# Modulated layer norm, multi-head attention and top-2 mixture of experts

A Trainium2 kernel in raw Bass, and a series of changes to it. Each change is traced through the code, then its result is given.

The kernel runs a software pipeline over batches: the sync, scalar and vector engines walk `for step in range(-AHEAD, B + 4)`, the last two with eight `j` slots per step, and different stages of different batches share a step. The vector engine takes layer norm statistics, q and k are split into three bf16 parts held in `parts`, the first two cast by the scalar engine, and DMAs stack these parts into `qs` and `kd`, which are rings of three batches. The tensor engine forms scores, weighted values, projections and router logits through PSUM. Afterwards tokens are gathered, run through expert tiles in a ring of three, scattered and combined. Ordering between engines and DMA queues, and between a write and a later read on one engine, comes from explicit counting semaphores such as `stack_in`, `ln1_steps` and `veps_ok`.

## The inputs

The reference program's inputs, by name, type and shape:

~~~text
L0_attn_x: float32 [8, 256, 128]
L0_attn_wq: float32 [128, 128]
L0_attn_bq: float32 [128]
L0_attn_wk: float32 [128, 128]
L0_attn_bk: float32 [128]
L0_attn_wv: float32 [128, 128]
L0_attn_bv: float32 [128]
L0_attn_wo: float32 [128, 128]
L0_attn_bo: float32 [128]
L0_ffn_gate: float32 [128, 8]
L0_ffn_experts_w1: float32 [8, 128, 512]
L0_ffn_experts_w2: float32 [8, 512, 128]
L0_ffn_experts_w3: float32 [8, 128, 512]
L0_c: float32 [8, 128]
L0_wmod: float32 [128, 768]
~~~

## The kernel

This version passes the check below. Parts that the changes do not touch are left out, as marked.

~~~python
from contextlib import ExitStack
import numpy as np
import concourse.bass as bass
from concourse import mybir
P = 128
ALU = mybir.AluOpType
ACT = mybir.ActivationFunctionType
AX = mybir.AxisListType
F32 = mybir.dt.float32
BF16 = mybir.dt.bfloat16
I32 = mybir.dt.int32
U32 = mybir.dt.uint32
H2 = 2
D = 8
NPAIR = 8
QP = (0, 0, 0, 1, 1, 2)
KP = (0, 1, 2, 0, 1, 0)
NSLOT = len(QP)
HROWS = NSLOT * D
SROWS = H2 * HROWS
RING = 3
VRING = 4
AHEAD = 2
VCOL = 32
PRING = 8
MASKED = -1e30
EPS = 1e-5
ONE_PAIR = 1.0 + 127 / 2.0 ** 16
def first(v):
    return isinstance(v, int) and v == 0
def adaln_attention_moe(nc, x, wq, bq, wk, bk, wv, bv, wo, bo, gate, w1, w2, w3, c, wmod, out):
    B, L, C = x.shape
    NT = B * L // P
    E, _, I = w1.shape
    NC = I // P
    NTOK = B * L
    TOPK = 2
    NTILE = (TOPK * NTOK - E) // P + E
    TRING = 3
    ROUND = 1.5 * 2.0 ** 23
    assert L == 2 * P and C == P and NTILE % TRING == 0
    with ExitStack() as ctx:
        def sb(name, shape, dt=F32):
            return ctx.enter_context(nc.sbuf_tensor(name, shape, dt))
        def sem(name):
            return ctx.enter_context(nc.semaphore(name))
        mod_d = nc.dram_tensor("mod_d", [B, 5 * P], F32, kind="Internal").ap()
        h2_d = nc.dram_tensor("h2_d", [B * L, C], F32, kind="Internal").ap()
        y_d = nc.dram_tensor("y_d", [TOPK * NTOK + NTILE * P, C], F32, kind="Internal").ap()
# ... lines 50 to 98 left out
        qkf = sb("qkf", [P, 2, L])
        parts = sb("parts", [P, 2, 2, 3, L], BF16)
        resid = sb("resid", [P, 2, L])
        qs = sb("qs", [P, RING, NPAIR, L], BF16)
        kd = sb("kd", [P, RING, H2, NPAIR, L], BF16)
        vx = sb("vx", [P, VRING, 2, NPAIR, H2, VCOL])
# ... lines 105 to 129 left out
        wraw = start[:, 6 * C:8 * C].rearrange("p (w c) -> p w c", c=C)
        routing = qs[:].rearrange("p r q t -> p (r q t)")
        used_routing = [0]
        def routing_buf(dt, *dims):
            n = int(np.prod(dims)) * (2 if dt == F32 else 1)
            v = routing[:, used_routing[0]:used_routing[0] + n]
            used_routing[0] += n
            v = v.bitcast(dt) if dt == F32 else v
            names = " ".join("abc"[:len(dims)])
            return v.rearrange(f"p ({names}) -> p {names}", **{k: d for k, d in zip("abc", dims)})
# ... lines 140 to 147 left out
        def moe_buf(n):
            v = moe[:, used_moe[0]:used_moe[0] + n]
            used_moe[0] += n
            return v
# ... lines 152 to 163 left out
        psA = ctx.enter_context(nc.psum_tensor("psA", [P, 2, 2, 512], F32))
        psB = ctx.enter_context(nc.psum_tensor("psB", [P, 2, 512], F32))
        psO = ctx.enter_context(nc.psum_tensor("psO", [P, 2, L], F32))
        psM = ctx.enter_context(nc.psum_tensor("psM", [P, 512], F32))
# ... lines 168 to 170 left out
        def stack_words(r):
            return kd[:, r].rearrange("p h q t -> p h (q t)").bitcast(F32)
        def late(b):
            return psA[:, 0, 0, :] if b == B - 1 else psM
        gathered = [sem(f"gathered{r}") for r in range(TRING)]
        scattered = [sem(f"scattered{r}") for r in range(TRING)]
        s = {n: sem(n) for n in (
            "moe_w route_const iota_steps picks_ready rank_ps pos_steps sel_ready rhs0_ready rhs1_ready lhs_ready inv_ps idx_ready te_ready wt_steps wt_exp "
            "xsT_first xsT_ps xsT_ready g_ps u_ps silu_ready hid_ready w1_ready w3_ready w2_ready y_ps y_ready "
            "y_in0 y_in1 y_in2 y_in3 y0_scaled comb_ready out_ready0 out_ready1 out_ready2 out_ready3 out_stored "
            "x_in0 x_in1 x_in2 c_in wmod_in0 wmod_in1 w_in wv_in wo_in consts masks zero_ready pair_ready cT_ps e_c silu_c silu_steps modT_ps modrow_ps modT_ok mod_steps mod_stored wqk_ok "
            "ln1_steps veps_ok rstd_ok stack_const0 stack_const1 vx_zero vx_ones "
            "xn_ready xnT_ps hT_ready qk_ps qkf_ready part_cast part1_cast resid_ready part2_ready v_ps v_ready "
            "scoresA rowmax half_max mT_ps mT_ready emin_ready m_in0 m_in1 "
            "scoresB exped masked pv o_ready oT_ps pad_ready den_steps normed aT_ps aT_ready op_ps t1_ready xg_ready x1_ready "
            "ln2_steps rs2_ready xn2_ready h2m_ready h2_ready h2T_ps h2T_ready lg_ps lg_ready top_ready h2_stored0 h2_stored1"
        ).split()}
        mod_in = [sem(f"mod_in{b}") for b in range(B)]
        stack_in = [sem(f"stack_in{i}") for i in range(RING)]
        block = ctx.enter_context(nc.Block())
        tok = lambda ap: ap.rearrange("b (t p) c -> p (b t) c", p=P)
        rounds = NTILE // TRING - 1
        NMOVES = (1 + H2) * NSLOT
        @block.sync
        def _(sp):
            def load_x(i, lo, hi):
                sp.dma_start(x_sb[:, lo:hi, :], tok(x)[:, lo:hi, :]).then_inc(s[f"x_in{i}"], 16)
            load_x(0, 0, 2)
            sp.dma_start(wraw[:, 0, :], wq).then_inc(s["w_in"], 16)
            sp.dma_start(wraw[:, 1, :], wk).then_inc(s["w_in"], 16)
            for i, bias in enumerate((bq, bk)):
                for h in range(H2):
                    sp.dma_start(bqk[64 * h:64 * h + 64, i:i + 1],
                                 bias.rearrange("(p h d o) -> h d p o", p=NPAIR, h=H2, o=1)[h],
                                 allow_slow_non_contiguous=True).then_inc(s["w_in"], 16)
            sp.dma_start(wv_sb[:], wv).then_inc(s["wv_in"], 16)
            for kt in range(2):
                sp.dma_start(bv_sb[:, kt], bv.partition_broadcast(P)).then_inc(s["wv_in"], 16)
            load_x(1, 2, 6)
            load_x(2, 6, NT)
            sp.dma_start(wo_sb[:], wo).then_inc(s["wo_in"], 16)
            sp.dma_start(gate_sb[:], gate).then_inc(s["wo_in"], 16)
            def move_part(b, part):
                r = b % RING
                sp.wait_ge(s[("part_cast", "part1_cast", "part2_ready")[part]], b + 1)
                if part == 0 and b == 0:
                    sp.wait_ge(s["stack_const0"], 1)
                elif part == 0 and b < RING:
                    sp.wait_ge(s["stack_const1"], b)
                if part == 0 and b >= RING:
                    sp.wait_ge(s["scoresB"], 16 * (b - RING + 1))
                for slot in range(NSLOT):
                    if QP[slot] == part and b >= 1:
                        sp.dma_start(qs[16 * slot:16 * slot + 16, r], parts[:, b % 2, 0, part, :]).then_inc(stack_in[r], 16)
                    if KP[slot] == part:
                        for h in range(H2):
                            lo = 16 * slot + D * h
                            sp.dma_start(kd[lo:lo + D, r, h], parts[64 * h:64 * h + 64, b % 2, 1, part, :]).then_inc(stack_in[r], 16)
            def move_parts(b):
                for part in range(3):
                    move_part(b, part)
            def load_experts(e):
                for w_sb, w in ((w1_sb, w1), (w3_sb, w3)):
                    sp.dma_start(w_sb[:, e:e + 2], w[e:e + 2].rearrange("e c i -> c e i")).then_inc(s["moe_w"], 16)
                sp.dma_start(w2_sb[:, e:e + 2].rearrange("p e k c -> p (e k) c"),
                             w2[e:e + 2].rearrange("e (k p) c -> p (e k) c", p=P)).then_inc(s["moe_w"], 16)
            def store_mod_rows():
                sp.wait_ge(s["mod_steps"], 7)
                sp.dma_start(mod_d, modrow[:, 0:5, :].rearrange("b r c -> b (r c)")).then_inc(s["mod_stored"], 16)
            def broadcast_mod_rows(b):
                sp.wait_ge(s["mod_stored"], 16)
                sp.dma_start(mod_sb[:, b].rearrange("p r c -> p (r c)"), mod_d[b].partition_broadcast(P)).then_inc(mod_in[b], 16)
            for step in range(-AHEAD, B + 4):
                if step == 0:
                    store_mod_rows()
                if RING <= step + AHEAD - 1 < B:
                    move_parts(step + AHEAD - 1)
                if 0 <= step + AHEAD < RING:
                    move_parts(step + AHEAD)
                if 2 <= step < 2 + E // 2:
                    load_experts(2 * (step - 2))
                if 0 <= step < B:
                    broadcast_mod_rows(step)
                if 0 <= step - 3 < B:
                    a = step - 3
                    sp.wait_ge(s["h2_ready"], a + 1)
                    sp.dma_start(h2_d.rearrange("(b t p) c -> b p t c", t=2, p=P)[a], h2[:, a % 2]).then_inc(s[f"h2_stored{a % 2}"], 16)
            for i in range(2):
                sp.wait_ge(s[f"h2_stored{i}"], 16 * (B // 2))
            for r in range(TRING):
                sp.wait_ge(scattered[r], 16 * (NTILE // TRING))
            n = NT // 4
            y_t = y_d[0:TOPK * NTOK].rearrange("(k t p) c -> p k t c", k=TOPK, p=P)
            for i in range(4):
                for k in range(TOPK):
                    sp.dma_start(y01[:, k, n * i:n * i + n], y_t[:, k, n * i:n * i + n]).then_inc(s[f"y_in{i}"], 16)
            for i in range(4):
                sp.wait_ge(s[f"out_ready{i}"], 1)
                sp.dma_start(tok(out)[:, n * i:n * i + n], outb[:, n * i:n * i + n]).then_inc(s["out_stored"], 16)
            sp.wait_ge(s["out_stored"], 64)
        @block.scalar
        def _(act):
            act.dma_start(c_sb[:], c).then_inc(s["c_in"], 16)
            act.dma_start(wmod_sb[:, 0:2 * C], wmod[:, 0:2 * C]).then_inc(s["wmod_in0"], 16)
            act.wait_ge(s["cT_ps"], 1)
            nc.scalar.activation(cT[:, 1, :], psM[:, 0:B], ACT.Exp, scale=-1.0).then_inc(s["e_c"], 1)
            act.dma_start(wmod_sb[:, 2 * C:6 * C], wmod[:, 2 * C:6 * C]).then_inc(s["wmod_in1"], 16)
            act.dma_start(bo8[:], bo.partition_broadcast(B)).then_inc(s["wmod_in1"], 16)
            def fill_vx(r):
                v = vx[:, r].rearrange("p k q h c -> p (k q h c)")
                nc.scalar.copy(v, zero_f[:].broadcast_to([P, v.shape[1]])).then_inc(s["vx_zero"], 1)
            act.wait_ge(s["pair_ready"], 1)
            nc.scalar.copy(stack_words(0), one_pair[:].rearrange("p (h o) -> p h o", o=1).broadcast_to([P, H2, NPAIR * L // 2])).then_inc(s["stack_const0"], 1)
            act.wait_ge(s["zero_ready"], 1)
            fill_vx(0)
            def modulate(b):
                act.wait_ge(s["xnT_ps"], b + 1)
                if b == 0:
                    act.wait_ge(s["modT_ok"], 2)
                if b >= 1:
                    act.wait_ge(s["v_ps"], b)
                nc.scalar.activation(hT[:], psM[:, 0:L], ACT.Identity, scale=modT[:, 1, b:b + 1],
                                     bias=modT[:, 0, b:b + 1]).then_inc(s["hT_ready"], 1)
            def qk_copy(b):
                act.wait_ge(s["qk_ps"], b + 1)
                if b == 0:
                    act.wait_ge(s["wqk_ok"], 3)
                if b >= 1:
                    act.wait_ge(s["resid_ready"], b)
                nc.scalar.activation(qkf[:, 0, :], psM[:, 0:L], ACT.Identity, bias=bqk[:, 2:3],
                                     scale=float(D) ** -0.5).then_inc(s["qkf_ready"], 1)
                nc.scalar.activation(qkf[:, 1, :], psM[:, L:2 * L], ACT.Identity,
                                     bias=bqk[:, 1:2]).then_inc(s["qkf_ready"], 1)
            def cast_part(b):
                act.wait_ge(s["qkf_ready"], 2 * b + 2)
                if b >= 2:
                    act.wait_ge(stack_in[(b - 2) % RING], NMOVES * 16 * ((b - 2) // RING + 1))
                nc.scalar.copy(parts[:, b % 2, :, 0, :], qkf[:]).then_inc(s["part_cast"], 1)
            def cast_part1(b):
                act.wait_ge(s["resid_ready"], b + 1)
                nc.scalar.copy(parts[:, b % 2, :, 1, :], resid[:]).then_inc(s["part1_cast"], 1)
            def move_q_first(part):
                act.wait_ge(s[("part_cast", "part1_cast", "part2_ready")[part]], 1)
                if part == 0:
                    act.wait_ge(s["stack_const0"], 1)
                for slot in range(NSLOT):
                    if QP[slot] == part:
                        act.dma_start(qs[16 * slot:16 * slot + 16, 0], parts[:, 0, 0, part, :]).then_inc(stack_in[0], 16)
            def m_copy(b, half):
                act.wait_ge(s["mT_ps"], 2 * b + half + 1)
                if b >= 2:
                    act.wait_ge(s[f"m_in{half}"], 16 * (b - 1))
                nc.scalar.copy(mT[:, b % 2, half, :], psM[0:8, 0:P].bitcast(BF16)).then_inc(s["mT_ready"], 1)
                act.wait_ge(s["mT_ready"], 2 * b + half + 1)
                if b >= RING:
                    act.wait_ge(s["scoresB"], 16 * (b - RING + 1))
                act.dma_start(qs[SROWS:SROWS + H2, b % RING, 4 * half:4 * half + 4, :],
                              mT[:, b % 2, half, :]).then_inc(s[f"m_in{half}"], 16)
                if b >= 3:
                    act.wait_ge(s["pad_ready"], b - 2)
                nc.scalar.activation(emin[:, b % 3, half], negmb[:, b % 2, half], ACT.Exp).then_inc(s["emin_ready"], 1)
            def exps(b, j):
                n = NPAIR * b + j
                if n == 0:
                    act.wait_ge(s["wqk_ok"], 2)
                    act.wait_ge(s["modrow_ps"], 1)
                for kt in range(2):
                    act.wait_ge(s["scoresB"], 2 * n + kt + 1)
                    if n >= PRING and j % 4 == 0:
                        act.wait_ge(s["pv"], 4 * (n // 4 - 1))
                    nc.scalar.activation(probs[:, kt, n % PRING], psB[:, kt, :].rearrange("p (h q) -> p h q", h=H2),
                                         ACT.Exp).then_inc(s["exped"], 1)
            def o_copy(b):
                act.wait_ge(s["pv"], 8 * (b + 1))
                if b >= 1:
                    act.wait_ge(s["oT_ps"], b)
                nc.scalar.copy(oS[:], psO[:]).then_inc(s["o_ready"], 1)
            def aT_copy(b):
                act.wait_ge(s["aT_ps"], b + 1)
                if b >= 1:
                    act.wait_ge(s["op_ps"], b)
                nc.scalar.copy(aT[:], late(b)[:, 0:L]).then_inc(s["aT_ready"], 1)
            def h2T_copy(b):
                act.wait_ge(s["h2T_ps"], b + 1)
                if b >= 1:
                    act.wait_ge(s["lg_ps"], b)
                nc.scalar.copy(h2T[:], late(b)[:, 0:L]).then_inc(s["h2T_ready"], 1)
            for step in range(-AHEAD, B + 4):
                has = lambda b: 0 <= b < B
                for j in range(NPAIR):
                    if j == 0 and has(step - 4):
                        h2T_copy(step - 4)
                    if j == 0 and has(step + AHEAD):
                        modulate(step + AHEAD)
                    if step == -AHEAD and j == 1:
                        fill_vx(1)
                        fill_vx(2)
                    if step == -AHEAD and j == 5:
                        fill_vx(3)
                    if j == 2 and has(step - 1):
                        m_copy(step - 1, 1)
                    if j == 3 and has(step + AHEAD):
                        qk_copy(step + AHEAD)
                    if j == 4 and has(step + AHEAD):
                        cast_part(step + AHEAD)
                    if j == (4 if step == -AHEAD else 6) and has(step + AHEAD):
                        cast_part1(step + AHEAD)
                    if j == 4 and step == -AHEAD:
                        for part in range(3):
                            move_q_first(part)
                    if j == 5 and has(step):
                        m_copy(step, 0)
                    if j == 7 and has(step - 2):
                        aT_copy(step - 2)
                    if has(step - 1):
                        exps(step - 1, j)
                    if j == 3 and has(step - 2):
                        o_copy(step - 2)
            act.wait_ge(s["sel_ready"], 1)
            nc.scalar.activation(inv_rhs[:, 0], inv_sel[:], ACT.Copy, scale=iota_p[:, 0:1]).then_inc(s["rhs0_ready"], 1)
            act.wait_ge(s["wt_steps"], 1)
            nc.scalar.activation(wts[:, 1, :], wts[:, 0, :], ACT.Exp).then_inc(s["wt_exp"], 1)
            def silu(m, r):
                act.wait_ge(s["g_ps"], m + 1)
                nc.scalar.activation(gate_act[:, r], psG[r], ACT.Silu).then_inc(s["silu_ready"], 1)
            def y_copy(n, r, turn):
                act.wait_ge(s["y_ps"], n + 1)
                if not first(turn):
                    act.wait_ge(scattered[r], 16 * turn)
                nc.scalar.copy(ys[:, r], psY).then_inc(s["y_ready"], 1)
            def w3_copy(n, r):
                e = act.value_load(tile_e[0:1, bass.ds(n, 1)], min_val=0, max_val=E - 1)
                nc.scalar.copy(w3_t[:, r], w3_sb[:, bass.ds(e, 1), :].rearrange("c o i -> c (o i)")).then_inc(s["w3_ready"], 1)
            def xsT_copy(n, r):
                act.wait_ge(*((s["xsT_first"], 1) if first(n) else (s["xsT_ps"], n)))
                nc.scalar.copy(xsT[:, r], psX).then_inc(s["xsT_ready"], 1)
            act.wait_ge(s["te_ready"], 1)
            act.wait_ge(s["moe_w"], 16 * 3 * (E // 2))
            act.wait_ge(s["lhs_ready"], 2 * NT)
            w3_copy(0, 0)
            xsT_copy(0, 0)
            w3_copy(1, 1)
            xsT_copy(1, 1)
            silu(0, 0)
            def three_tiles(it):
                for r in range(TRING):
                    n = it * TRING + r
                    if not first(n):
                        act.wait_ge(s["u_ps"], n)
                    w3_copy(n + 2, (r + 2) % TRING)
                    silu(n + 1, (r + 1) % TRING)
                    xsT_copy(n + 2, (r + 2) % TRING)
                    y_copy(n, r, it)
            for it in range(rounds):
                three_tiles(it)
            act.wait_ge(s["u_ps"], rounds * TRING)
            w3_copy(NTILE - 1, 2)
            for r in range(TRING):
                if r < TRING - 1:
                    silu(rounds * TRING + r + 1, r + 1)
                if r < TRING - 2:
                    xsT_copy(rounds * TRING + r + 2, r + 2)
# ... lines 433 to 439 left out
        def _(pool):
# ... lines 441 to 459 left out
            def ln1_rstd(b):
                pool.wait_ge(s["veps_ok"], b + 1)
                nc.gpsimd.tensor_tensor(rstd[:, 2 * b:2 * b + 2], veps[:, 2 * b:2 * b + 2], neghalf[:, 0:2],
                                        ALU.pow).then_inc(s["rstd_ok"], 1)
# ... lines 464 to 477 left out
            def part2(b):
                pool.wait_ge(s["part1_cast"], b + 1)
                nc.gpsimd.tensor_tensor(parts[:, b % 2, :, 2, :], resid[:], parts[:, b % 2, :, 1, :], ALU.subtract).then_inc(s["part2_ready"], 1)
            def pad_term(b):
                pool.wait_ge(s["emin_ready"], 2 * b + 2)
# ... lines 483 to 491 left out
            def xg(b):
                for t in range(2):
                    v = x_sb[:, 2 * b + t, :]
                    last = nc.gpsimd.tensor_tensor(v, v, mod_sb[:, b, 4, :], ALU.add)
                last.then_inc(s["xg_ready"], 1)
            def x1_sum(b):
                pool.wait_ge(s["t1_ready"], 2 * b + 2)
                pool.wait_ge(s["xg_ready"], b + 1)
                nc.gpsimd.tensor_tensor(x_sb[:, 2 * b:2 * b + 2, :], t1[:], x_sb[:, 2 * b:2 * b + 2, :],
                                        ALU.add).then_inc(s["x1_ready"], 1)
            def ln2_rstd(b):
                pool.wait_ge(s["ln2_steps"], 3 * b + 3)
                nc.gpsimd.tensor_tensor(rs2[:], ve2[:], neghalf[:, 0:2], ALU.pow).then_inc(s["rs2_ready"], 1)
            def h2_scale(b):
                pool.wait_ge(s["xn2_ready"], 2 * b + 2)
                if b >= 1:
                    pool.wait_ge(s["h2_ready"], b)
                for t in range(2):
                    nc.gpsimd.tensor_tensor(h2m[:, t], xn2[:, t], mod_sb[:, b, 2, :], ALU.mult).then_inc(s["h2m_ready"], 1)
# ... lines 511 to 563 left out
            def gather(n):
                r = n % TRING
                pool.indirect_dma_start(xs[:, r], None, h2_d, bass.IndirectOffsetOnAxis(ap=gat_idx[:, n:n + 1], axis=0)).then_inc(gathered[r], 16)
            def scatter(n):
                r = n % TRING
                pool.wait_ge(s["y_ready"], n + 1)
                pool.indirect_dma_start(y_d, bass.IndirectOffsetOnAxis(ap=sca_idx[:, n:n + 1], axis=0), ys[:, r], None).then_inc(scattered[r], 16)
# ... lines 571 to 584 left out
        def _(dve):
            def ln1_stats(b):
                if b in (0, 1, 3):
                    dve.wait_ge(s[f"x_in{min(b, 2)}"], 16)
                for i in range(2 * b, 2 * b + 2):
                    last = nc.vector.bn_stats(stats[:, i, :], x_sb[:, i, :])
                last.then_inc(s["ln1_steps"], 1)
                dve.wait_ge(s["ln1_steps"], 2 * b + 1)
                for i in range(2 * b, 2 * b + 2):
                    last = nc.vector.bn_aggr(mv[:, i, :], stats[:, i, :])
                last.then_inc(s["ln1_steps"], 1)
                dve.wait_ge(s["ln1_steps"], 2 * b + 2)
                nc.vector.tensor_scalar(veps[:, 2 * b:2 * b + 2], mv[:, 2 * b:2 * b + 2, 1], EPS, None,
                                        ALU.add).then_inc(s["veps_ok"], 1)
            def normalise(b):
# ... lines 600 to 606 left out
                last.then_inc(s["xn_ready"], 1)
            ln1_stats(0)
            dve.wait_ge(s["e_c"], 1)
            nc.vector.tensor_scalar(cT[:, 0, :], cT[:, 1, :], 1.0, None, ALU.add).then_inc(s["silu_steps"], 1)
# ... lines 611 to 642 left out
            def residual(b):
                dve.wait_ge(s["part_cast"], b + 1)
                if b >= 1:
                    dve.wait_ge(s["part2_ready"], b)
                nc.vector.tensor_tensor(resid[:], qkf[:], parts[:, b % 2, :, 0, :], ALU.subtract).then_inc(s["resid_ready"], 1)
            def part2_first(b):
                dve.wait_ge(s["part1_cast"], b + 1)
                nc.vector.tensor_tensor(parts[:, b % 2, :, 2, :], resid[:], parts[:, b % 2, :, 1, :], ALU.subtract).then_inc(s["part2_ready"], 1)
            def values(b):
                dve.wait_ge(s["v_ps"], b + 1)
                if b == 0:
                    dve.wait_ge(s["wv_in"], 48)
                if b < VRING:
                    dve.wait_ge(s["vx_zero"], b + 1)
                if b >= VRING:
                    dve.wait_ge(s["pv"], 8 * (b - VRING + 1))
                for par in range(H2):
                    last = nc.vector.tensor_tensor(
                        vx[:, b % VRING].rearrange("p k q h c -> p (k q) h c")[:, :, par, D * par:D * par + D],
                        psM[:, 0:2 * C].rearrange("p (q h d) -> p q h d", h=H2, d=D)[:, :, par, :],
                        bv_sb[:].rearrange("p k (q h d) -> p (k q) h d", h=H2, d=D)[:, :, par, :], ALU.add)
                last.then_inc(s["v_ready"], 1)
            def row_max(b, j):
                n = NPAIR * b + j
                dve.wait_ge(s["scoresA"], n + 1)
                if j == 0 and b >= 2:
                    dve.wait_ge(s["half_max"], 2 * (b - 1))
                nc.vector.tensor_reduce(negm[:, b % 2, :, :, j],
                                        psA[:, n % 2].rearrange("p q (h k) -> p q h k", h=H2),
                                        AX.X, ALU.max, negate=True).then_inc(s["rowmax"], 1)
            def half_max(b, half):
                dve.wait_ge(s["rowmax"], NPAIR * b + 4 * half + 4)
                if b >= 2:
                    dve.wait_ge(s["mT_ps"], 2 * (b - 2) + half + 1)
                    dve.wait_ge(s["emin_ready"], 2 * (b - 2) + half + 1)
                nc.vector.tensor_scalar(negmb[:, b % 2, half], negm[:, b % 2, :, :, 4 * half:4 * half + 4],
                                        0.0, None, ALU.min).then_inc(s["half_max"], 1)
# ... lines 680 to 695 left out
            def gate_attn(b):
                dve.wait_ge(mod_in[b], 16)
                dve.wait_ge(s["op_ps"], b + 1)
                if b >= 1:
                    dve.wait_ge(s["x1_ready"], b)
                nc.vector.tensor_tensor(t1[:], late(b)[:, 0:2 * C].rearrange("p (t c) -> p t c", c=C),
                                        mod_sb[:, b, 0:1, :].broadcast_to([P, 2, C]), ALU.mult).then_inc(s["t1_ready"], 2)
            def x1_last(b):
                dve.wait_ge(s["t1_ready"], 2 * b + 2)
                dve.wait_ge(s["xg_ready"], b + 1)
                v = x_sb[:, 2 * b:2 * b + 2, :]
                nc.vector.tensor_tensor(v, t1[:], v, ALU.add).then_inc(s["x1_ready"], 1)
# ... lines 708 to 726 left out
                    dve.wait_ge(s["rs2_ready"], b)
                nc.vector.tensor_scalar(ve2[:], mv2[:, :, 1], EPS, None, ALU.add).then_inc(s["ln2_steps"], 1)
            def ln2_normalise(b):
                dve.wait_ge(s["rs2_ready"], b + 1)
                if b >= 1:
                    dve.wait_ge(s["h2m_ready"], 2 * b)
                for t in range(2):
                    nc.vector.tensor_scalar(xn2[:, t], x_sb[:, 2 * b + t, :], mv2[:, t, 0:1], rs2[:, t:t + 1],
                                            ALU.subtract, ALU.mult).then_inc(s["xn2_ready"], 1)
            def top2(b):
                dve.wait_ge(s["lg_ps"], b + 1)
                nc.vector.tensor_copy(lg[:, 2 * b:2 * b + 2, :],
                                      late(b)[:, 0:16].rearrange("p (t e) -> p t e", e=8)).then_inc(s["lg_ready"], 1)
                dve.wait_ge(s["lg_ready"], b + 1)
                for t in range(2 * b, 2 * b + 2):
                    last = nc.vector.max(top[:, t, :], lg[:, t, :])
                    last.then_inc(s["top_ready"], 1)
                dve.wait_ge(s["top_ready"], 4 * b + 2)
                for t in range(2 * b, 2 * b + 2):
                    nc.vector.max_index(topi[:, t, :], top[:, t, :], lg[:, t, :]).then_inc(s["top_ready"], 1)
                dve.wait_ge(s["top_ready"], 4 * b + 4)
                tt = slice(2 * b, 2 * b + 2)
                nc.vector.tensor_copy(topf[:, tt], topi[:, tt, 0:TOPK]).then_inc(s["picks_ready"], 1)
                dve.wait_ge(s["picks_ready"], 6 * b + 1)
                if b == 0:
                    dve.wait_ge(s["route_const"], 10)
                for k in range(TOPK):
                    nc.vector.tensor_tensor(pick[:, k, tt], iota_e[:].rearrange("p (o e) -> p o e", o=1).broadcast_to([P, 2, E]),
                                            topf[:, tt, k:k + 1].broadcast_to([P, 2, E]), ALU.is_equal).then_inc(s["picks_ready"], 1)
                dve.wait_ge(s["picks_ready"], 6 * b + 3)
                nc.vector.tensor_tensor(used[:, tt], pick[:, 0, tt], pick[:, 1, tt], ALU.add).then_inc(s["picks_ready"], 1)
                dve.wait_ge(s["picks_ready"], 6 * b + 4)
                for i in range(2):
                    nc.vector.tensor_tensor(before[:, 2 * b + i + 1], before[:, 2 * b + i], used[:, 2 * b + i],
                                            ALU.add).then_inc(s["picks_ready"], 1)
                    dve.wait_ge(s["picks_ready"], 6 * b + 5 + i)
            for step in range(-AHEAD, B + 4):
                if step == -1:
                    mod_rows()
                has = lambda b: 0 <= b < B
                for j in range(NPAIR):
                    if j == 1 and has(step - 3):
                        gate_attn(step - 3)
                    if j == 1 and step - 3 == B - 1:
                        x1_last(step - 3)
                    if j == 7 and has(step - 4):
                        top2(step - 4)
                    if j == 3 and has(step - 3):
                        ln2_stats(step - 3)
                    if j == 4 and step == -AHEAD:
                        residual(0)
                        part2_first(0)
                        ln1_stats(1)
                    if j == 4 and has(step + AHEAD):
                        values(step + AHEAD)
                    if j == 6 and has(step - 2):
                        normalise_attn(step - 2)
                    if has(step):
                        row_max(step, j)
                    if j == 0 and has(step - 1):
                        half_max(step - 1, 1)
                    if j == 1 and step > -AHEAD and has(step + AHEAD + 1):
                        ln1_stats(step + AHEAD + 1)
                    if j == 3 and has(step):
                        half_max(step, 0)
                    if j == 4 and has(step - 3):
                        ln2_normalise(step - 3)
                    if j == 4 and step - 3 == B - 1:
                        h2_last(step - 3)
                    if j == 5 and step > -AHEAD and has(step + AHEAD):
                        residual(step + AHEAD)
                    if j == 7 and step == 1 - AHEAD:
                        part2_first(1)
                    if j == 7 and has(step + AHEAD + 1):
                        normalise(step + AHEAD + 1)
            count = [0]
            def step_done(ins):
                count[0] += 1
                ins.then_inc(s["pos_steps"], 1)
                dve.wait_ge(s["pos_steps"], count[0])
            nc.vector.tensor_tensor(wts[:, 0, :], top[:, :, 1], top[:, :, 0], ALU.subtract).then_inc(s["wt_steps"], 1)
            dve.wait_ge(s["rank_ps"], 1)
            step_done(nc.vector.tensor_scalar(ntile_e[:, 0], psR[:, NT * E:(NT + 1) * E], P / 2 - 0.5, 1.0 / P, ALU.add, ALU.mult))
            step_done(nc.vector.tensor_scalar(ntile_e[:, 1], ntile_e[:, 0], ROUND, None, ALU.add))
            step_done(nc.vector.tensor_scalar(upto[:, 0, E:], ntile_e[:, 1], -ROUND, None, ALU.add))
            for i in range(3):
                d = 1 << i
                step_done(nc.vector.tensor_tensor(upto[:, i + 1, E:], upto[:, i, E:], upto[:, i, E - d:2 * E - d], ALU.add))
            step_done(nc.vector.scalar_tensor_tensor(
                out=place[:], in0=upto[:, 3:4, E - 1:2 * E - 1].broadcast_to([P, NT, E]), scalar=float(P),
                in1=psR[:, 0:NT * E].rearrange("p (t e) -> p t e", e=E), op0=ALU.mult, op1=ALU.add))
            for k in range(TOPK):
                last = nc.vector.tensor_tensor(picked[:, k], pick[:, k], place[:], ALU.mult)
            step_done(last)
            step_done(nc.vector.tensor_reduce(pos[:, 0].rearrange("p (k t) -> p k t", k=TOPK), picked[:], AX.X, ALU.add))
            step_done(nc.vector.tensor_scalar(pos[:, 1], pos[:, 0], 0.5 - P / 2, 1.0 / P, ALU.add, ALU.mult))
            step_done(nc.vector.tensor_scalar(pos[:, 2], pos[:, 1], ROUND, None, ALU.add))
            step_done(nc.vector.tensor_scalar(pos[:, 3], pos[:, 2], -ROUND, None, ALU.add))
            step_done(nc.vector.scalar_tensor_tensor(out=pos[:, 4], in0=pos[:, 3], scalar=-float(P), in1=pos[:, 0],
                                                     op0=ALU.mult, op1=ALU.add))
            nkt = TOPK * NT
            nc.vector.tensor_tensor(
                inv_sel[:], iota_a[:].rearrange("p (o a) -> p o a", o=1).broadcast_to([P, nkt, NTILE]),
                pos[:, 3].rearrange("p (k o) -> p k o", o=1).broadcast_to([P, nkt, NTILE]), ALU.is_equal).then_inc(s["sel_ready"], 1)
            for i in range(nkt):
                ins = nc.vector.tensor_scalar(inv_lhs[:, i], iota_c[:], pos[:, 4, i:i + 1], None, ALU.is_equal)
                ins.then_inc(s["lhs_ready"], 1)
            dve.wait_ge(s["inv_ps"], 1)
            row, kt = psM[:, 0:NTILE], psM[:, NTILE:2 * NTILE]
            step_done(nc.vector.tensor_copy(inv[:, 4], kt))
            step_done(nc.vector.scalar_tensor_tensor(out=inv[:, 0], in0=inv[:, 4], scalar=float(P), in1=row, op0=ALU.mult, op1=ALU.add))
            nc.vector.tensor_scalar(inv[:, 1], inv[:, 4], NT + 0.5, -float(NTOK), ALU.is_ge, ALU.mult)
            step_done(nc.vector.scalar_tensor_tensor(out=inv[:, 2], in0=inv[:, 4], scalar=0.5, in1=dump_row[:], op0=ALU.is_lt, op1=ALU.mult))
            step_done(nc.vector.scalar_tensor_tensor(out=inv[:, 3], in0=inv[:, 0], scalar=-float(P), in1=inv[:, 1], op0=ALU.add, op1=ALU.add))
# ... lines 841 to 852 left out
            def gate_hidden(m, r):
                dve.wait_ge(s["silu_ready"], m + 1)
                dve.wait_ge(s["u_ps"], m + 1)
                nc.vector.tensor_tensor(hid[:, r], psU[r], gate_act[:, r], ALU.mult).then_inc(s["hid_ready"], 1)
            def expert(n):
                return dve.value_load(tile_e[0:1, bass.ds(n, 1)], min_val=0, max_val=E - 1)
            def weights_copy(n, r, e):
                nc.vector.tensor_copy(w1_t[:, r], w1_sb[:, bass.ds(e, 1), :].rearrange("c o i -> c (o i)")).then_inc(s["w1_ready"], 1)
                nc.vector.tensor_copy(w2_t[:, r], w2_sb[:, bass.ds(e, 1)].rearrange("p o k c -> p (o k c)")).then_inc(s["w2_ready"], 1)
# ... lines 862 to 888 left out
        def _(pe):
            last_psM = [None]
            def take_psM(release, value):
                if last_psM[0]:
                    pe.wait_ge(*last_psM[0])
                last_psM[0] = (s[release], value)
            last_late = [(s["rowmax"], NPAIR * B)]
            def take_late(b, release, value):
                if b < B - 1:
                    take_psM(release, value)
                else:
                    pe.wait_ge(*last_late[0])
                    last_late[0] = (s[release], value)
# ... lines 902 to 911 left out
            def mod_matmul():
                pe.wait_ge(s["wmod_in1"], 32)
                nc.tensor.matmul(psO[0:B].rearrange("b h q -> b (h q)"), cT[:, 3, :], wmod_sb[:, 2 * C:6 * C],
                                 start=True, stop=True).then_inc(s["modrow_ps"], 1)
            def xn_T(b):
                pe.wait_ge(s["xn_ready"], b + 1)
                take_psM("hT_ready", b + 1)
                for t in range(2):
                    last = nc.tensor.transpose(psM[:, t * P:(t + 1) * P], xn[:, b % 2, t, :], ident[:])
                last.then_inc(s["xnT_ps"], 1)
            def project_qk(b):
                if b == 0:
                    pe.wait_ge(s["wqk_ok"], 2)
                take_psM("qkf_ready", 2 * b + 2)
                for i in range(2):
                    last = nc.tensor.matmul(psM[:, i * L:(i + 1) * L], wqk[:, i, :], hT[:], start=True, stop=True)
                last.then_inc(s["qk_ps"], 1)
# ... lines 929 to 935 left out
            def scores_A(b, j):
                n = NPAIR * b + j
                if j == 0:
                    pe.wait_ge(stack_in[b % RING], 16 * NMOVES * (b // RING + 1))
                if n >= 2:
                    pe.wait_ge(s["rowmax"], n - 1)
                r = b % RING
                for qt in range(2):
                    nc.tensor.matmul(psA[:, n % 2, qt, :].rearrange("p (h k) -> p h k", h=H2),
                                     qs[0:SROWS, r, j, qt * P:(qt + 1) * P], kd[0:SROWS, r, :, j, :], start=True, stop=False)
                    off = (1 - qt) * P
                    last = nc.tensor.matmul(psA[:, n % 2, qt, :].rearrange("p (h k) -> p h k", h=H2)[:, :, off:off + P],
# ... lines 948 to 957 left out
            def scores_B(b, j, kt):
# ... lines 959 to 964 left out
                for h in range(H2):
                    last = nc.tensor.matmul(psB[:, kt, h * L:(h + 1) * L], kd[0:SROWS + H2, r, h, j, kt * P:(kt + 1) * P],
                                            qs[0:SROWS + H2, r, j, :], start=True, stop=True)
                last.then_inc(s["scoresB"], 1)
            def weigh_values(b, i):
# ... lines 970 to 993 left out
            def attn_T(b):
                take_late(b, "aT_ready", b + 1)
                for t in range(2):
                    last = nc.tensor.transpose(late(b)[:, t * P:(t + 1) * P], attn[:, t, :], ident[:])
                last.then_inc(s["aT_ps"], 1)
# ... lines 999 to 1005 left out
            def h2_T(b):
                pe.wait_ge(s["h2_ready"], b + 1)
                take_late(b, "h2T_ready", b + 1)
                for t in range(2):
                    last = nc.tensor.transpose(late(b)[:, t * P:(t + 1) * P], h2[:, b % 2, t, :], ident[:])
                last.then_inc(s["h2T_ps"], 1)
            def logits(b):
                take_late(b, "lg_ready", b + 1)
                for t in range(2):
                    last = nc.tensor.matmul(late(b)[:, 8 * t:8 * t + 8], h2T[:, t * P:(t + 1) * P], gate_sb[:], start=True, stop=True)
                last.then_inc(s["lg_ps"], 1)
# ... lines 1017 to 1074 left out
            def xs_T(n, r, turn, done="xsT_ps"):
                pe.wait_ge(gathered[r], 16 * (turn + 1))
                nc.tensor.transpose(psX, xs[:, r], ident[:]).then_inc(s[done], 1)
# ... lines 1078 to 1098 left out
            def three_tiles(it):
                for r in range(TRING):
                    n = it * TRING + r
                    up(n + 1, (r + 1) % TRING)
                    xs_T(n + 2, (r + 2) % TRING, it + (r + 2) // TRING)
                    down(n, r)
# ... lines 1105 to 1113 left out
_INS = ("L0_attn_x", "L0_attn_wq", "L0_attn_bq", "L0_attn_wk", "L0_attn_bk", "L0_attn_wv", "L0_attn_bv", "L0_attn_wo", "L0_attn_bo",
        "L0_ffn_gate", "L0_ffn_experts_w1", "L0_ffn_experts_w2", "L0_ffn_experts_w3", "L0_c", "L0_wmod")
def kernel(**inputs):
# ... lines 1117 to 1122 left out
    for name in _INS:
        a = _np.ascontiguousarray(inputs[name])
        arrays[f"in_{name}_dram"] = a
        args.append(nc.dram_tensor(f"in_{name}_dram", a.shape, _mybir.dt.from_np(a.dtype), kind="ExternalInput").ap())
    shape = inputs["L0_attn_x"].shape
    out = nc.dram_tensor("out_0_dram", shape, _mybir.dt.float32, kind="ExternalOutput").ap()
# ... lines 1129 to 1132 left out
~~~

## The check

Each version is built for the chip and then run in the instruction-level simulator with its race detector on. The run must end, and the outputs must be finite and agree with the reference within bounds. A version can fail by a data race (a PSUM bank conflict among them), a semaphore race, a deadlock, NaN or inf, wrong values, a read of memory that it has not written, or a refusal by the build. The simulator fills memory that was never written with NaN and refuses most reads of bytes that still belong to an earlier tile.

## Change 1, to the kernel above

~~~diff
--- before.py
+++ after.py
@@ -220,7 +220,7 @@
                 if part == 0 and b >= RING:
                     sp.wait_ge(s["scoresB"], 16 * (b - RING + 1))
                 for slot in range(NSLOT):
-                    if QP[slot] == part and b >= 1:
+                    if QP[slot] == part:
                         sp.dma_start(qs[16 * slot:16 * slot + 16, r], parts[:, b % 2, 0, part, :]).then_inc(stack_in[r], 16)
                     if KP[slot] == part:
                         for h in range(H2):
@@ -309,13 +309,6 @@
             def cast_part1(b):
                 act.wait_ge(s["resid_ready"], b + 1)
                 nc.scalar.copy(parts[:, b % 2, :, 1, :], resid[:]).then_inc(s["part1_cast"], 1)
-            def move_q_first(part):
-                act.wait_ge(s[("part_cast", "part1_cast", "part2_ready")[part]], 1)
-                if part == 0:
-                    act.wait_ge(s["stack_const0"], 1)
-                for slot in range(NSLOT):
-                    if QP[slot] == part:
-                        act.dma_start(qs[16 * slot:16 * slot + 16, 0], parts[:, 0, 0, part, :]).then_inc(stack_in[0], 16)
             def m_copy(b, half):
                 act.wait_ge(s["mT_ps"], 2 * b + half + 1)
                 if b >= 2:
@@ -375,9 +368,6 @@
                         cast_part(step + AHEAD)
                     if j == (4 if step == -AHEAD else 6) and has(step + AHEAD):
                         cast_part1(step + AHEAD)
-                    if j == 4 and step == -AHEAD:
-                        for part in range(3):
-                            move_q_first(part)
                     if j == 5 and has(step):
                         m_copy(step, 0)
                     if j == 7 and has(step - 2):
@@ -776,7 +766,6 @@
                     if j == 4 and step == -AHEAD:
                         residual(0)
                         part2_first(0)
-                        ln1_stats(1)
                     if j == 4 and has(step + AHEAD):
                         values(step + AHEAD)
                     if j == 6 and has(step - 2):
@@ -785,7 +774,7 @@
                         row_max(step, j)
                     if j == 0 and has(step - 1):
                         half_max(step - 1, 1)
-                    if j == 1 and step > -AHEAD and has(step + AHEAD + 1):
+                    if j == 1 and has(step + AHEAD + 1):
                         ln1_stats(step + AHEAD + 1)
                     if j == 3 and has(step):
                         half_max(step, 0)
~~~

The q moves of batch 0 go from `move_q_first` on the scalar queue into `move_part` on the sync queue, and `ln1_stats(1)` goes from the `j == 4` block of the first step to its `j == 1` slot. Two things are to be checked: whether `stack_in[0]` receives exactly `NMOVES` increments of 16 for batch 0, and whether `ln1_stats` runs once per batch, in batch order.

`QP` names part 0 three times, part 1 twice and part 2 once, so `move_part` now issues 6 q DMAs for batch 0. `KP` with two heads gives 12 k DMAs. That is 18, equal to `NMOVES = (1 + H2) * NSLOT`, and each carries `.then_inc(stack_in[r], 16)` with `r` 0, which makes 288. The calls of `move_q_first` are gone, so each q slot is moved once. `scores_A` awaits 288 for batch 0, the full sum. The removed waits on `part_cast`, `part1_cast`, `part2_ready` and `stack_const0` at 1 are the ones `move_part` already makes.

`ln1_stats(0)` stands before the loop. At step -2 and `j == 1`, `step + AHEAD + 1` is 1; each later step gives the next batch, so the calls run once each and in order. A call adds 2 to `ln1_steps`, so batch 1 starts at 2 and its own instructions supply 3 and 4. Its `x_in1` comes from `load_x(1, 2, 6)`, which the sync queue issues ahead of any wait, and `normalise(1)` follows at `j == 7`.

Verdict: it passes the check.

Result: the version passed the check.

## Change 2, on top of change 1

This one passes the check and is taken as given; a later change starts from it.

~~~diff
--- before.py
+++ after.py
@@ -309,6 +309,13 @@
             def cast_part1(b):
                 act.wait_ge(s["resid_ready"], b + 1)
                 nc.scalar.copy(parts[:, b % 2, :, 1, :], resid[:]).then_inc(s["part1_cast"], 1)
+            def move_q_first(part):
+                act.wait_ge(s[("part_cast", "part1_cast", "part2_ready")[part]], 1)
+                if part == 0:
+                    act.wait_ge(s["stack_const0"], 1)
+                for slot in range(NSLOT):
+                    if QP[slot] == part:
+                        act.dma_start(qs[16 * slot:16 * slot + 16, 0], parts[:, 0, 0, part, :]).then_inc(stack_in[0], 16)
             def m_copy(b, half):
                 act.wait_ge(s["mT_ps"], 2 * b + half + 1)
                 if b >= 2:
~~~

## Change 3, on top of change 1

~~~diff
--- before.py
+++ after.py
@@ -766,6 +766,7 @@
                     if j == 4 and step == -AHEAD:
                         residual(0)
                         part2_first(0)
+                        ln1_stats(1)
                     if j == 4 and has(step + AHEAD):
                         values(step + AHEAD)
                     if j == 6 and has(step - 2):
@@ -774,7 +775,7 @@
                         row_max(step, j)
                     if j == 0 and has(step - 1):
                         half_max(step - 1, 1)
-                    if j == 1 and has(step + AHEAD + 1):
+                    if j == 1 and step > -AHEAD and has(step + AHEAD + 1):
                         ln1_stats(step + AHEAD + 1)
                     if j == 3 and has(step):
                         half_max(step, 0)
~~~

The change puts `ln1_stats(1)` after `part2_first(0)` in the first step and restores `step > -AHEAD` to the `j == 1` guard, with the q moves of batch 0 still on the sync queue. Two things are to be checked: whether `ln1_stats` runs exactly once for each batch, and whether `move_part` makes every q move of batch 0 that `stack_in[0]` must count.

At step -2 the restored `step > -AHEAD` is false, so the `j == 1` slot calls nothing and `ln1_stats(1)` runs only at `j == 4`. Step -1 gives `step + AHEAD + 1` = 2, and each later step gives the next batch. With `ln1_stats(0)` ahead of the loop, every batch has one call, in order. Batch 1 finds `ln1_steps` at 2 and its own `bn_stats` and `bn_aggr` supply the 3 and 4 it awaits. `residual(0)` and `part2_first(0)` in front of it wait for `part_cast` and `part1_cast` at 1, which are batch 0 counts. `normalise(1)` comes later, at `j == 7`.

In `move_part` the q condition is `if QP[slot] == part:` for every batch. For batch 0, part 0 makes 3 q and 6 k DMAs, part 1 makes 2 and 4, part 2 makes 1 and 2. The sum is 18, which at 16 each is 288. `scores_A` awaits `16 * NMOVES` = 288, so all 18 have landed when it starts.

Verdict: it passes the check.

Result: the version passed the check.

## Change 4, to the kernel above

~~~diff
--- before.py
+++ after.py
@@ -776,7 +776,6 @@
                     if j == 4 and step == -AHEAD:
                         residual(0)
                         part2_first(0)
-                        ln1_stats(1)
                     if j == 4 and has(step + AHEAD):
                         values(step + AHEAD)
                     if j == 6 and has(step - 2):
@@ -785,7 +784,7 @@
                         row_max(step, j)
                     if j == 0 and has(step - 1):
                         half_max(step - 1, 1)
-                    if j == 1 and step > -AHEAD and has(step + AHEAD + 1):
+                    if j == 1 and has(step + AHEAD + 1):
                         ln1_stats(step + AHEAD + 1)
                     if j == 3 and has(step):
                         half_max(step, 0)
~~~

The change removes `ln1_stats(1)` from the `j == 4` block of the first step and drops `step > -AHEAD` from the `j == 1` guard, so that guard makes the call. Two things are to be checked: whether `x_in1` can arrive without any vector work queued behind the earlier wait, and whether `ln1_steps` and `veps_ok` advance once per batch in the order their waits assume.

`x_in1` is raised by 16 by the single DMA of `load_x(1, 2, 6)`. In the sync block this call stands above the step loop, and no `sp.wait_ge` is executed before it. The vector engine now stops for it at `j == 1`, with `residual(0)` and `part2_first(0)` queued behind. Those hold back `resid_ready` and `part2_ready`, which `cast_part1(0)` and `move_part(0, 2)` need, but the load is issued ahead of both. The wait is therefore met whatever the vector engine does.

`ln1_stats(0)` runs before the loop and leaves `ln1_steps` at 2 and `veps_ok` at 1. At step -2, `step + AHEAD + 1` is 1, so the guard calls batch 1; step -1 calls batch 2, and so on, with the `j == 4` call gone. Batch 1 awaits 3 and 4, raised by its own last `bn_stats` and last `bn_aggr`, and only then writes `veps[:, 2 * b:2 * b + 2]` and raises `veps_ok` to 2. `ln1_rstd(1)` awaits exactly 2. Each batch adds 2 and 1, so the thresholds match throughout.

Verdict: it passes the check.

Result: the version passed the check.

## Change 5, on top of change 4

~~~diff
--- before.py
+++ after.py
@@ -776,6 +776,7 @@
                     if j == 4 and step == -AHEAD:
                         residual(0)
                         part2_first(0)
+                        ln1_stats(1)
                     if j == 4 and has(step + AHEAD):
                         values(step + AHEAD)
                     if j == 6 and has(step - 2):
~~~

The change adds an `ln1_stats(1)` call after `part2_first(0)` in the first step, while the `j == 1` guard stays without `step > -AHEAD`. Two things are to be checked: whether every write of `mv` and `veps` for batch 1 is ordered against its readers, and whether the `ln1_steps` count reaches `2 * b + 1` and `2 * b + 2` only when batch `b`'s own instructions have completed.

At step -2 the `j == 1` guard calls `ln1_stats(1)`, since `step + AHEAD + 1` is 1, and the added line calls it again at `j == 4`. Both calls write `mv[:, i, :]` for `i` 2 and 3 and `veps[:, 2:4]`. The first call raises `veps_ok` to 2, on which `ln1_rstd(1)` reads `veps` on another engine, while `ln1_stats` waits only on `x_in` and `ln1_steps`. No wait there keeps the second `veps` write off that read. This is a fault, but the write stands last in the second call.

`ln1_steps` is 2 after batch 0 and 4 after the first batch 1 call. In the second call `bn_stats` rewrites `stats[:, 2, :]` and `stats[:, 3, :]`; then `dve.wait_ge(s["ln1_steps"], 2 * b + 1)` asks for 3 and passes on the old count. `bn_aggr` reads `stats[:, 2, :]` without waiting for the new write. The Trainium skill's VectorE page says that program order and the drain do not make such a same-engine read safe and that AWS's compiler treats it as needing a semaphore, so this earlier instruction is a data race on `stats`.

Verdict: it fails with a data race.

Result: the version failed with a data race.

~~~text
RaceCondition: Single-core race (core 0)
READ(stats) without proper synchronization with prior op WRITE(stats) which is DVE instruction #25, but this READ is only synchronized with DVE instructions through #23.
Prior Instruction I-2538 : DVE BNStats wait:S[x_in1]>=16 out=[dt.float32@stats_set+12:[[96, 128], [1, 6]]] in=[dt.float32@x_sb_set+256:[[2048, 128], [1, 128]]] 
Current Instruction I-2541 : DVE BNStatsAggregate wait:S[ln1_steps]>=3 out=[dt.float32@mv_set+4:[[32, 128], [1, 2]]] in=[dt.float32@stats_set+12:[[96, 128], [1, 6]]] 
~~~

## Change 6, to the kernel above

~~~diff
--- before.py
+++ after.py
@@ -220,7 +220,7 @@
                 if part == 0 and b >= RING:
                     sp.wait_ge(s["scoresB"], 16 * (b - RING + 1))
                 for slot in range(NSLOT):
-                    if QP[slot] == part and b >= 1:
+                    if QP[slot] == part:
                         sp.dma_start(qs[16 * slot:16 * slot + 16, r], parts[:, b % 2, 0, part, :]).then_inc(stack_in[r], 16)
                     if KP[slot] == part:
                         for h in range(H2):
~~~

The change drops `b >= 1` from the condition in `move_part`, so the sync queue issues q moves for batch 0 too, and leaves `move_q_first` and its calls as they are. Two things are to be checked: whether `stack_in[0]` reaches `16 * NMOVES` only after every batch 0 move has landed, and whether all writes to each `qs` row of ring entry 0 are ordered.

For batch 0 `move_part` now issues 6 q and 12 k DMAs, and `move_q_first` still issues 6 q DMAs on the scalar queue. All 24 add 16 to `stack_in[0]`, 384 in total, while `scores_A` awaits `16 * NMOVES` = 288. That value can be made up with some of the 24 unfinished, so it no longer shows that every move has landed. This fault bites later, where `scores_A` reads the stacks or `cast_part(2)`, which awaits the same 288, rewrites `parts[:, 0]`.

Slot 0 shows the earlier one. `move_part(0, 0)` on the sync queue writes `qs[0:16, 0]` once `part_cast` and `stack_const0` reach 1. `move_q_first(0)` stands behind `cast_part1(0)` on the scalar queue, waits for the same two semaphores, and writes the same `qs[0:16, 0]`. Neither waits on `stack_in[0]`. The Trainium skill's DMA page says that only a waited completion semaphore orders two DMAs, so the scalar queue's write races with the sync queue's write of `qs`. Both copy the same `parts` rows, so the overlap alone leaves equal bytes; the short count is what a chip could suffer from.

Verdict: it fails with a data race.

Result: the version failed with a data race.

~~~text
RaceCondition: Single-core race (core 0)
WRITE(qs) without proper synchronization with prior op WRITE(qs) that updates stack_in0 to 16, but this WRITE only waited on stack_in0 >= 0. Both are SDMA packets (numbered per (queue, engine) ring, over the whole run, in the order their producers registered them): prior is packets on HWDGE queue of SP (qSPDynamicHW) engines 0,1,2,3,4,5,6,7,8,9,10,11,12,13,14,15 (#14 on engine 0); current is packets on HWDGE queue of Activation (qActDynamicHW) engines 0,1,2,3,4,5,6,7,8,9,10,11,12,13,14,15 (#4 on engine 0): different DMA queues, and nothing but a waited semaphore orders packets across queues. R [cut]
[cut]
~~~

## Change 7, on top of change 2

~~~diff
--- before.py
+++ after.py
@@ -773,6 +773,7 @@
                     if j == 4 and step == -AHEAD:
                         residual(0)
                         part2_first(0)
+                        ln1_stats(1)
                     if j == 4 and has(step + AHEAD):
                         values(step + AHEAD)
                     if j == 6 and has(step - 2):
@@ -781,7 +782,7 @@
                         row_max(step, j)
                     if j == 0 and has(step - 1):
                         half_max(step - 1, 1)
-                    if j == 1 and has(step + AHEAD + 1):
+                    if j == 1 and step > -AHEAD and has(step + AHEAD + 1):
                         ln1_stats(step + AHEAD + 1)
                     if j == 3 and has(step):
                         half_max(step, 0)
~~~

The change puts `ln1_stats(1)` after `part2_first(0)` in the first step and restores `step > -AHEAD` to the `j == 1` guard; the definition of `move_q_first` stays. Two things are to be checked: whether the batch 0 q moves are issued from one queue only, matching the `stack_in[0]` threshold, and whether `ln1_stats(1)` runs once, ahead of `normalise(1)`.

`move_q_first` is defined in the scalar block, but the step loop there contains no call of it, so it emits no DMA. The q moves come from `move_part` on the sync queue, where `if QP[slot] == part:` holds once for each of 6 slots. Slot `n` writes rows `16 * slot:16 * slot + 16`, so the six cover rows 0 to 95 without overlap. With 12 k moves the count is 18 DMAs of 16, or 288. `scores_A` for batch 0 awaits 288, and `cast_part(2)` awaits `NMOVES * 16` = 288 before it rewrites `parts[:, 0]`.

At step -2 `step > -AHEAD` is false, so only the `j == 4` block calls `ln1_stats(1)`. The `j == 1` slot resumes at step -1 with batch 2. `ln1_steps` is 2 when batch 1 starts, and its `bn_stats` and `bn_aggr` raise it to the 3 and 4 it awaits; `veps_ok` then becomes 2, the value `ln1_rstd(1)` awaits. `normalise(1)` is issued at `j == 7` of the same step, three slots later on the same in-order queue.

Verdict: it passes the check.

Result: the version passed the check.
